# A change to a kernel

A Trainium2 kernel in Tile. Each change is traced through the code before it is run; then its result is given, and at the end why.

## The inputs

The reference program's inputs, by name, type and shape:

~~~text
x: float32 [16, 256, 256]
itok_B_0_6: int32 [16]
L0_cond_down_w: float32 [8, 256, 128]
L0_cond_down_b: float32 [8, 128]
L0_cond_up_w: float32 [8, 128, 256]
L0_cond_up_b: float32 [8, 256]
L0_cond_ln_g: float32 [8, 256]
L0_cond_ln_b: float32 [8, 256]
L0_ffn_gate_w: float32 [256, 8]
L0_ffn_gate_b: float32 [8]
L0_ffn_sh_w1: float32 [256, 1024]
L0_ffn_sh_b1: float32 [1024]
L0_ffn_sh_w2: float32 [1024, 256]
L0_ffn_sh_b2: float32 [256]
L0_ffn_ew1: float32 [8, 256, 1024]
L0_ffn_eb1: float32 [8, 1024]
L0_ffn_ew2: float32 [8, 1024, 256]
L0_ffn_eb2: float32 [8, 256]
~~~

## The kernel

This version passes the check below. Parts that the changes do not touch are left out, as marked.

~~~python
from contextlib import ExitStack, nullcontext
import concourse.bass as bass
import concourse.tile as tile
from concourse import mybir
from concourse.bass import ds
from concourse.masks import make_identity
from concourse._compat import with_exitstack
F32 = mybir.dt.float32
F16 = mybir.dt.float16
I32 = mybir.dt.int32
AF = mybir.ActivationFunctionType
ALU = mybir.AluOpType
AX = mybir.AxisListType
PSUM = bass.MemoryType.PSUM
DRAM = bass.MemoryType.DRAM
P = 128
NB = 16
S = 256
D = 256
FF = 1024
E = 8
NT = NB * S
NTILE = NT // P
NC = FF // P
KC = D // P
BLK = 256
NSTAT = 2
NFULL = 32 - NSTAT * E
STREAM = (0, (NFULL + 2) // 3, (NFULL + 2) // 3 + (NFULL + 1) // 3)
NHALF = 24
SURE = 5
TOP_AT = 18
# ... lines 33 to 39 stand in the diff
TG = 1024
P0_AT = 3
RATIO = 1.2
N_ACT = 10
N_TAB = 3
TINY = 75
N_AHEAD = 16
ALT = (3, 5, 7)
# ... lines 48 to 50 left out
POOLED = tuple(range(0, NB, 2))
# ... lines 52 to 56 left out
WCOLS = O_W2 + 2 * NC * D
TAILF = 11 + D
EXP_MASK = 0x7F800000
S_BITS = float((127 + 14 + 127) << 23)
R_BITS = float(14 << 23)
ROOT_S_BITS = float(204 << 23)
ROOT_R_BITS = float(50 << 23)
LN_EPS = 1e-5
RSQRT_SEED = float(0x5F3759DF)
@with_exitstack
def adapter_moe_kernel(
    ctx: ExitStack,
    tc: tile.TileContext,
    x: bass.AP,
    xT: bass.AP,
    ids: bass.AP,
    adp: bass.AP,
    rows: bass.AP,
    lngb: bass.AP,
    gate_w: bass.AP,
    gate_b: bass.AP,
    ew: bass.AP,
    eb2: bass.AP,
    sb2: bass.AP,
    out: bass.AP,
):
    nc = tc.nc
    keep = ctx.enter_context(tc.tile_pool(name="keep", bufs=1))
    hp = ctx.enter_context(tc.tile_pool(name="hp", bufs=2))
    dp = ctx.enter_context(tc.tile_pool(name="dp", bufs=1, space=DRAM))
    ps_a = ctx.enter_context(tc.tile_pool(name="ps_a", bufs=3, space=PSUM))
    ps_y = ctx.enter_context(tc.tile_pool(name="ps_y", bufs=1, space=PSUM))
    early = ctx.enter_context(ExitStack())
# ... lines 90 to 98 stand in the diff
    xlnT = const([P, NB, 2, KC, S], F16, "xlnT")
    wsh = const([P, WCOLS], F16, "wsh")
    tsh = const([P, 11], F32, "tsh")
    L = const([P, NTILE, E], F32, "L")
    oh = const([P, 2, NTILE, E], F32, "oh")
    m1 = const([P, NTILE], F32, "m1")
    sli = const([P, 2, NTILE], I32, "sli")
    tst = [const([P, TAILF], F32, f"tst{i}") for i in range(NBUF)]
    ident = const([P, P], F16, "ident")
    make_identity(nc, ident)
    def pow2_scales(m, s_bits, r_bits):
        n = m.shape[1]
        e = hp.tile([P, n], I32, tag=f"p2e{n}", name=f"p2e{n}")
        nc.vector.tensor_scalar(m, m, 1e-18, None, ALU.max)
        nc.vector.tensor_scalar(e, m.bitcast(I32), EXP_MASK, None, ALU.bitwise_and)
        nc.vector.tensor_scalar(s_bits.bitcast(I32), e, -1.0, S_BITS, ALU.mult, ALU.add)
        nc.vector.tensor_scalar(r_bits.bitcast(I32), e, R_BITS, None, ALU.subtract)
    def pow2_root_ops(v, s_bits, r_bits):
        n = v.shape[1]
        e = hp.tile([P, n], I32, tag=f"p2e{n}", name=f"p2e{n}")
        V = nc.vector
        return (
            lambda: V.tensor_scalar(v, v, 1e-36, None, ALU.max),
            lambda: V.tensor_scalar(
                e, v.bitcast(I32), 24, 23, ALU.logical_shift_right, ALU.logical_shift_left
            ),
            lambda: V.tensor_scalar(
                s_bits.bitcast(I32), e, -1.0, ROOT_S_BITS, ALU.mult, ALU.add
            ),
            lambda: V.tensor_scalar(r_bits.bitcast(I32), e, ROOT_R_BITS, None, ALU.add),
        )
    def pow2_root_scales(v, s_bits, r_bits):
        for f in pow2_root_ops(v, s_bits, r_bits):
            f()
    def allmax(dst, src):
        nc.gpsimd.partition_all_reduce(dst, src, P, bass.bass_isa.ReduceOp.max)
# ... lines 135 to 141 stand in the diff
    hbound = const([P, 1], F32, "hbound")
    mx = const([P, 2], F32, "mx")
    sx = const([P, 2], F32, "sx")
    rx = const([P, 2], F32, "rx")
    rlog = const([P, 1], F32, "rlog")
    gw = const([P, 2, KC, E], F16, "gw")
    def x_scales():
        nc.vector.tensor_reduce(amx0[:, 0:1], gb_t[:, 0:16], AX.X, ALU.max, apply_absolute_value=True)
        nc.vector.tensor_reduce(amx0[:, 1:2], gb_t[:, 16:32], AX.X, ALU.max, apply_absolute_value=True)
        nc.vector.tensor_reduce(amx0[:, 2:3], gw32, AX.XY, ALU.max, apply_absolute_value=True)
        allmax(amx, amx0)
        nc.vector.tensor_tensor(hbound, amx[:, 0:1], amx[:, 1:2], ALU.add)
        nc.vector.scalar_tensor_tensor(
            hbound, hbound, 2.0 * 256.0 * 256.0, hbound, ALU.mult, ALU.mult
        )
        nc.vector.tensor_scalar(mx[:, 0:1], amx[:, 0:1], 16.0, amx[:, 1:2], ALU.mult, ALU.add)
        nc.vector.tensor_copy(mx[:, 1:2], amx[:, 2:3])
        pow2_scales(mx, sx, rx)
        nc.vector.tensor_tensor(rlog, rx[:, 0:1], rx[:, 1:2], ALU.mult)
        nc.vector.tensor_scalar(gw[:, 0], gw32, sx[:, 1:2], None, ALU.mult)
        nc.vector.scalar_tensor_tensor(
            gw[:, 1], gw32, sx[:, 1:2], gw[:, 0], ALU.mult, ALU.subtract
        )
    pooled = []
    def anchor(ins):
        pooled[:] = [getattr(ins, "ins", ins)]
    def rsqrt(pool, r, var, n):
        V = nc.vector
        t = pool.tile([P, n], F32, tag=f"rs_t{n}", name="rs_t")
        a = pool.tile([P, n], F32, tag=f"rs_a{n}", name="rs_a")
        V.tensor_scalar(a, var, LN_EPS, None, ALU.add)
        yield
        V.tensor_scalar(
            r.bitcast(I32), a.bitcast(I32), -0.5, RSQRT_SEED, ALU.mult, ALU.add
        )
        yield
        for _ in range(3):
            V.scalar_tensor_tensor(t, r, -0.5, r, ALU.mult, ALU.mult)
            yield
            V.tensor_tensor(t, t, a, ALU.mult)
            yield
            V.scalar_tensor_tensor(r, t, 1.5, r, ALU.add, ALU.mult)
# ... lines 184 to 187 left out
    pyt = [ps_y.tile([P, 2, D], F32, tag=f"py{t}", name=f"py{t}") for t in range(2)]
# ... lines 189 to 191 left out
    def halves(w):
        return w[:, O_W1 : O_W1 + 2 * KC * FF], w[:, O_W2 : O_W2 + 2 * NC * D]
    def mlp_steps(xin, w, tail, evac, nt=2, act_hi=False, hh=None):
        n_tok = nt * P
        if hh is None:
            hh = hp.tile([P, 2, NC, BLK], F16, tag="hh", name="hh")
# ... lines 198 to 200 left out
        def g1(c):
# ... lines 202 to 215 left out
            nc.scalar.activation(
# ... lines 217 to 220 left out
                scale=tail[:, 8:9],
            )
            if c % 4 == 3:
                hi = hh[:, 0, c - 3 : c + 1, 0:n_tok]
                h4 = h32[:, :, 0:n_tok]
                if act_hi:
                    nc.scalar.activation(hi, h4, AF.Copy, scale=tail[:, 9:10])
                else:
                    nc.vector.tensor_scalar(hi, h4, tail[:, 9:10], None, ALU.mult)
                later.append(
                    lambda: nc.vector.scalar_tensor_tensor(
                        hh[:, 1, c - 3 : c + 1, 0:n_tok], h4, tail[:, 9:10], hi,
                        ALU.mult, ALU.subtract,
                    )
                )
        def g2(c):
# ... lines 237 to 240 left out
            q, t = c // 2 // nt * 2 + c % 2, c // 2 % nt
            seq = [
                (hl, wl, k)
                for k in range(q * 2, q * 2 + 2)
                for hl, wl in ((0, 0), (0, 1), (1, 0))
            ]
            for i, (hl, wl, k) in enumerate(seq):
                mm = nc.tensor.matmul(
                    py[t],
                    hh[:, hl, k, t * P : (t + 1) * P],
# ... lines 251 to 254 left out
                last_mm[:] = [getattr(mm, "ins", mm)]
            if q == 3 and c % 2:
                later.append(lambda: evac(t, py[t]))
        return g1, g2, nt
# ... lines 259 to 261 left out
    def settle(n):
        ins = None
        for f in later[:n]:
            ins = f()
            ins = getattr(ins, "ins", ins)
        del later[:n]
        return ins
    def unit_steps(unit):
        g1, g2, nt = unit
        prev, pn = pend.pop() if pend else (None, 0)
        pend.append((g2, nt))
# ... lines 273 to 284 left out
    def flush():
        g2, nt = pend.pop()
        settle(9)
        for c in range(4 * nt):
            g2(c)
        settle(9)
    def shared_unit(b, act_hi=False):
        def evac(t, py):
            dst = base[:, 2 * b + t, :]
            nc.vector.scalar_tensor_tensor(dst, py, tsh[:, 10:11], dst, ALU.mult, ALU.add)
        return mlp_steps(xlnT[:, b], halves(wsh), tsh, evac, act_hi=act_hi)
# ... lines 296 to 298 left out
    junk = [xlnT[:, NB - 2 : NB].rearrange("p b l k s -> p (b l k s)")]
    def alloc_wst(pool):
        i = len(wst)
        wst.append(pool.tile([P, WCOLS], F16, tag=f"wst{i}", name=f"wst{i}", bufs=1))
    def prep_half(e, h):
        n = 2056 - 8 * h
        if e in ALT:
            o = h * 2 * 2056
            t = xlnT.rearrange("p b l k s -> p (b l k s)")[:, o : o + 2 * n].bitcast(F32)
        else:
            t = wp.tile([P, 2056], F32, tag="wf", name="wf", bufs=2)
# ... lines 310 to 313 left out
    class Prep:
# ... lines 315 to 326 left out
        def bmax(self):
            nc.vector.tensor_reduce(
                self.m0[:, 1:2], self.wf[0][:, 2048:2056], AX.X, ALU.max,
# ... lines 330 to 333 left out
        def hscale_step(self, i):
            m = self.m
            if i == 0:
                nc.vector.scalar_tensor_tensor(
                    m[:, 1:2], m[:, 1:2], 2.0, m[:, 1:2], ALU.mult, ALU.mult
                )
            else:
                nc.vector.scalar_tensor_tensor(
                    m[:, 1:2], m[:, 0:1], hbound, m[:, 1:2], ALU.mult, ALU.add
# ... lines 343 to 350 left out
        def tail1(self, tl):
            nc.vector.tensor_copy(tl[:, 0:8], self.wf[0][:, 2048:2056])
            nc.vector.tensor_tensor(tl[:, 8:9], rx[:, 0:1], self.rc[:, 0:1], ALU.mult)
            nc.vector.tensor_copy(tl[:, 9:10], self.sc[:, 1:2])
        def tail2(self, tl):
            rc = self.rc
            ins = nc.vector.tensor_tensor(tl[:, 10:11], rc[:, 1:2], rc[:, 2:3], ALU.mult)
            return getattr(ins, "ins", ins)
# ... lines 359 to 373 left out
        def hi(self, h):
            w, o = self.weights(), (O_W1, O_W2)[h]
            n = 2048 // HIP
            for i in range(HIP):
                ins = nc.scalar.activation(
                    w[:, o + i * n : o + (i + 1) * n], self.wf[h][:, i * n : (i + 1) * n],
                    AF.Copy, scale=self.sc[:, 2 * h : 2 * h + 1],
                )
            return getattr(ins, "ins", ins)
        def lo_steps(self, h):
            w, o = self.weights(), (O_W1, O_W2)[h]
            n = 2048 // LOP
            for i in range(LOP):
                ins = nc.vector.scalar_tensor_tensor(
# ... lines 388 to 390 left out
                    ALU.mult, ALU.subtract,
                )
                yield getattr(ins, "ins", ins)
        def lo(self, h):
            return list(self.lo_steps(h))[-1]
        def split_steps(self):
            e, tail = self.e, tst[self.e % NBUF]
            nc.vector.tensor_copy(tail[:, 0:11], self.tl)
            nc.sync.dma_start(tail[:, 11 : 11 + D], eb2[e : e + 1, :].partition_broadcast(P))
# ... lines 400 to 407 left out
    def run(steps):
        for _ in steps:
# ... lines 410 to 414 left out
    def load_xT(ap, b):
        xTt = ap.tile([P, KC, S], F32, tag="xTt", name="xTt", bufs=4)
        nc.sync.dma_start(xTt, xT[b])
        return xTt
    def adapter_load(ap, b, early=None, xTt=None):
        xt = ap.tile([P, 2, D], F32, tag="xt", name="xt", bufs=6)
        nc.sync.dma_start(xt, x[b * S : (b + 1) * S, :].rearrange("(t p) d -> p t d", p=P))
        if xTt is None:
            xTt = load_xT(ap, b)
        if early is not None:
            early()
# ... lines 426 to 442 stand in the diff
                pz, wa[:, k * P : (k + 1) * P], xTt[:, k, :], start=k == 0, stop=k == KC - 1
            )
        zT = ap.tile([P, S], F32, tag="zT", name="zT")
        return zT, lambda: nc.scalar.activation(zT, pz, AF.Relu, bias=wa[:, 512:513])
    def adapter_up(loaded, zT):
        wa = loaded[2]
        py = ps_t.tile([P, 2, D], F32, tag="pt", name="pya")
        for t in range(2):
            nc.tensor.matmul(
                py[:, t, :], zT[:, t * P : (t + 1) * P], wa[:, 256:512], start=True, stop=True
            )
        return py
    def adapter_stats(ap, loads, pys):
        n = len(loads)
        st = ap.tile([P, 2 * n, 6], F32, tag=f"st{n}", name="st")
        mv = ap.tile([P, 2 * n, 2], F32, tag=f"mv{n}", name="mv")
        rstd = ap.tile([P, 2 * n], F32, tag=f"rstd{n}", name="rstd")
        for i in range(n):
            y = loads[i][0]
            nc.vector.tensor_tensor(y, pys[i], y, ALU.add)
            yield 600
            for t in range(2):
                nc.vector.bn_stats(st[:, 2 * i + t, :], y[:, t, :])
                yield 335
        for j in range(2 * n):
            nc.vector.bn_aggr(mv[:, j, :], st[:, j, :])
# ... lines 469 to 502 stand in the diff
        pt = ps_t.tile([P, 2, KC, S], F16, tag="pt", name="ptx")
        for t in range(2):
            for l in range(2):
# ... lines 506 to 512 stand in the diff
        return lambda: nc.scalar.activation(xlnT[:, b], pt, AF.Copy)
    turned = []
    def gate(b):
        pg = ps_t.tile([P, 2, E], F32, tag="pt", name="pg")
        for t in range(2):
            tok = slice(t * P, (t + 1) * P)
            seq = [(xl, wl, k) for k in range(KC) for xl, wl in ((0, 0), (0, 1), (1, 0))]
            for i, (xl, wl, k) in enumerate(seq):
                nc.tensor.matmul(
                    pg[:, t, :], xlnT[:, b, xl, k, tok], gw[:, wl, k, :],
                    start=i == 0, stop=i == len(seq) - 1,
                )
        return lambda: nc.vector.scalar_tensor_tensor(
            L[:, 2 * b : 2 * b + 2, :], pg, rlog,
            gateb_b.unsqueeze(1).broadcast_to([P, 2, E]), ALU.mult, ALU.add,
        )
    room = base[:, NTILE - 1, :].bitcast(I32)
    scratch = []
    def iota_f(n, name, base=0, step=1, cm=0, dt=F32):
        if dt is I32:
            ti = const([P, n], I32, name)
        else:
            o = sum(scratch)
            ti = room[:, o : o + n]
            scratch.append(n)
        nc.gpsimd.iota(ti, pattern=[[step, n]], base=base, channel_multiplier=cm)
        if dt is I32:
            return ti
        tf = const([P, n], dt, name)
# ... lines 542 to 551 stand in the diff
    nc.vector.memset(ones, 1.0)
    mc = const([P, len(GRPS) + 1, E], F16, "mc")
    nc.vector.memset(mc[:, 0, :], 0.0)
    def route_top(rp, g):
        V = nc.vector
        j0, GRP = G0[g], GRPS[g]
        TJ = [P, GRP, E]
        js = slice(j0, j0 + GRP)
        rev_b = rev8.unsqueeze(1).broadcast_to(TJ)
        def rt(shape, dt, name):
            return rp.tile(shape, dt, tag=name, name=name)
        def first_max(src, m, o):
            i = rt([P, GRP], F32, "imax")
            t = rt(TJ, F32, "fm")
            V.tensor_reduce(m, src, AX.X, ALU.max)
            yield
            V.tensor_tensor(t, src, m.unsqueeze(2).broadcast_to(TJ), ALU.is_ge)
            yield
            V.tensor_tensor(t, t, rev_b, ALU.mult)
            yield
            V.tensor_reduce(i, t, AX.X, ALU.max)
            yield
            V.tensor_tensor(o, rev_b, i.unsqueeze(2).broadcast_to(TJ), ALU.is_equal)
# ... lines 575 to 577 left out
        L2 = rt(TJ, F32, "L2")
        V.scalar_tensor_tensor(L2, oh[:, 0, js, :], -3.0e38, Lg, ALU.mult, ALU.add)
        yield
        m2 = rt([P, GRP], F32, "m2")
        yield from first_max(L2, m2, oh[:, 1, js, :])
        M = rt(TJ, F16, "M")
        V.tensor_tensor(M, oh[:, 0, js, :], oh[:, 1, js, :], ALU.add)
        yield
        ms = rt([P, E], F32, "ms")
        V.tensor_reduce(ms, M.rearrange("p j e -> p e j"), AX.X, ALU.add)
        yield
        V.tensor_tensor(mc[:, g + 1, :], mc[:, g, :], ms, ALU.add)
# ... lines 590 to 598 left out
    def route_slots(rp, g, M):
        V = nc.vector
        j0, GRP = G0[g], GRPS[g]
        TJ = [P, GRP, E]
        js = slice(j0, j0 + GRP)
        def rt(shape, dt, name):
            return rp.tile(shape, dt, tag=name, name=name)
        pr = ps_t.tile(TJ, F32, tag="pt", name="pr")
        nc.tensor.matmul(pr, ltri, M, start=True, stop=False)
        for j in range(GRP - 1):
            n = GRP - 1 - j
            nc.tensor.matmul(
                pr[:, j + 1 :, :], ones, M[:, j : j + 1, :].broadcast_to([P, n, E]),
                start=False, stop=False,
            )
        nc.tensor.matmul(
            pr, ones, mc[:, g : g + 1, :].broadcast_to(TJ), start=False, stop=True
        )
        slot = rt(TJ, F32, "slot")
        V.tensor_tensor(slot, pr, vbase.unsqueeze(1).broadcast_to(TJ), ALU.add)
        yield
        t2 = rt([P, 2, GRP, E], F32, "t2")
        V.tensor_tensor(
            t2, oh[:, :, js, :], slot.unsqueeze(1).broadcast_to([P, 2, GRP, E]), ALU.mult
        )
        yield
        sl = rt([P, 2, GRP], F32, "sl")
        V.tensor_reduce(sl, t2, AX.X, ALU.add)
        yield
# ... lines 628 to 643 stand in the diff
    def apart(group, ins):
        ins = getattr(ins, "ins", ins)
        tc.declare_no_dep(ins, group=group, reason="rows of the scatters differ")
        tc.add_to_no_dep_group(group, ins)
# ... lines 648 to 657 stand in the diff
    stat = const([P, 3], I32, "stat")
# ... lines 659 to 673 stand in the diff
    ident32 = const([P, P], F32, "ident32")
    nc.vector.tensor_copy(ident32, ident)
    counted = []
    def block_table(rp, ahead):
        V = nc.vector
        def rt(shape, dt, name):
            return rp.tile(shape, dt, tag=name, name=name)
        pc = ps_t.tile([P, E], F32, tag="pt", name="pc")
        mm = nc.tensor.matmul(pc, ones, mc[:, len(GRPS), :], start=True, stop=True)
        counted.append(getattr(mm, "ins", mm))
# ... lines 684 to 689 stand in the diff
        V.tensor_scalar(ni[:, 1, :], rest, 1, None, ALU.bitwise_and)
        V.tensor_tensor(ni[:, 0, :], rest, ni[:, 1, :], ALU.subtract)
        n = rt([P, 2, E], F32, "n")
        V.tensor_copy(n, ni)
        rb = rt([P, 2, E], F32, "rb")
        V.tensor_copy(rb[:, 0, :], rbase[:, 0, :])
        V.tensor_tensor(rb[:, 1, :], rbase[:, 1, :], rest, ALU.add)
        ea = rt([P, 2, E], F32, "ea")
        eb = rt([P, 2, E], F32, "eb")
        V.tensor_copy(ea, n)
        ends, dst = ea, eb
        for sh in (1, 2, 4):
            V.tensor_copy(dst[:, :, 0:sh], ends[:, :, 0:sh])
            V.tensor_tensor(dst[:, :, sh:], ends[:, :, sh:], ends[:, :, : E - sh], ALU.add)
            ends, dst = dst, ends
        odd0 = rt([P, 1], F32, "odd0")
        V.tensor_scalar(odd0, ends[:, 0, E - 1 : E], float(2 * NFULL), None, ALU.max)
        V.tensor_scalar(ends[:, 1, :], ends[:, 1, :], odd0, None, ALU.add)
        starts = rt([P, 2, E], F32, "starts")
        V.tensor_tensor(starts, ends, n, ALU.subtract)
# ... lines 710 to 742 stand in the diff
        )
        prev = rt([1, NFULL], I32, "prev")
        V.tensor_copy(prev[:, 1:], metaf[:, 0, 0 : NFULL - 1])
        for r, i in enumerate(STREAM):
            V.memset(prev[:, i : i + 1], E - 3 + r)
        V.tensor_tensor(metaf[:, 1, :], metaf[:, 0, :], prev, ALU.not_equal)
        V.tensor_scalar(metah, ei[:, POS_H:NPOS], E - 1, None, ALU.min)
        V.tensor_copy(used, ends[:, 1, E - 1 : E])
    w1t = const([P, NTILE], F32, "w1t")
    w2t = const([P, NTILE], F32, "w2t")
    def top2_weights(rp):
        V = nc.vector
        T8 = [P, NTILE, E]
        def rt(shape, name):
            return rp.tile(shape, F32, tag=name, name=name, bufs=1)
        tmp = rt(T8, "tmp")
        ex = rt(T8, "ex")
        V.tensor_tensor(tmp, L, m1.unsqueeze(2).broadcast_to(T8), ALU.subtract)
        nc.scalar.activation(ex, tmp, AF.Exp)
        rs = rt([P, NTILE], "rs")
        V.tensor_reduce(rs, ex, AX.X, ALU.add)
        V.reciprocal(rs, rs)
        pv = rt([P, 2, NTILE], "pv")
        for c in range(2):
            V.tensor_tensor(tmp, ex, oh[:, c], ALU.mult)
            V.tensor_reduce(pv[:, c, :], tmp, AX.X, ALU.add)
            V.tensor_tensor(pv[:, c, :], pv[:, c, :], rs, ALU.mult)
        den = rt([P, NTILE], "den")
        V.tensor_tensor(den, pv[:, 0, :], pv[:, 1, :], ALU.add)
        V.tensor_scalar(den, den, 1e-9, None, ALU.add)
        V.reciprocal(den, den)
        V.tensor_tensor(w1t, pv[:, 0, :], den, ALU.mult)
        V.tensor_tensor(w2t, pv[:, 1, :], den, ALU.mult)
    alloc_wst(keep)
# ... lines 777 to 784 stand in the diff
                    yield False
                yield True
        fillers = shared_steps()
        clock = {"pe": 0.0, "dve": 0.0, "tiny": 75.0}
        delayed = []
        def at(k, f):
            delayed.append([k, f])
# ... lines 792 to 796 left out
        def substep():
# ... lines 798 to 800 left out
            scatter_ids(SCAT)
# ... lines 802 to 810 left out
        def pe(ns, k=0):
            clock["pe"] += ns
            for _ in range(k):
                substep()
        def merge(*gens):
            res = [[] for _ in gens]
# ... lines 817 to 832 left out
        ld, hl, ys = {}, {}, {}
        with tc.manual_schedule(engines=ALLE | {ET.Pool}):
            nc.scalar.activation(warm, half, AF.Gelu_apprx_tanh)
            pw = ps_a.tile([P, BLK], F32, tag="pa", name="pw")
            for _ in range(N_WARM):
                nc.tensor.matmul(pw, ones, ones.unsqueeze(1).broadcast_to([P, 2, P]), start=True, stop=True)
            nc.sync.dma_start(ids_sb, ids)
            def first():
                nc.sync.dma_start(gb_t, lngb)
                nc.sync.dma_start(gw32, gate_w)
                xTs.append(load_xT(ap, 1))
            xTs = []
            ld[0] = adapter_load(ap, 0, first)
            wf = [prep_half(E, 0)]
            ld[1] = adapter_load(ap, 1, xTt=xTs[0])
            ld[2] = adapter_load(ap, 2)
# ... lines 849 to 855 stand in the diff
                f()
                return adapter_up(ld[b], z)
            def now(gen):
                return [v for v in gen if not (v is None or isinstance(v, int))]
            adapter_x(ap, ld[0])
            py = up(0)
            ps = Prep(E, wf)
# ... lines 863 to 866 left out
            def few(n):
                for _ in range(n):
# ... lines 869 to 882 left out
            hl[0] = adapter_hi(ap, 0)
            adapter_lo(0, hl[0])
            los = ps.lo_steps(0)
            next(los)
            copied = adapter_T(0, hl[0])()
            hi1 = getattr(copied, "ins", copied)
# ... lines 889 to 891 left out
        with (
            tc.manual_schedule(engines={ET.SP, ET.DVE, ET.Pool, ET.Activation}),
            tc.issue_after(hi1), tc.issue_after(turned[0]),
        ):
# ... lines 896 to 912 left out
            hl[1] = adapter_hi(ap, 1)
# ... lines 914 to 917 left out
            adapter_lo(1, hl[1])
# ... lines 919 to 927 left out
        with tc.manual_schedule(engines={ET.SP}):
            NP = NB // 2
            lev, pys, preps = [], first_py, None
            def rest(n):
                for _ in range(n):
# ... lines 933 to 947 left out
            def norm(bs, n):
                yield from rest(n)
                for i, b in enumerate(bs):
                    for j, ns in enumerate(adapter_ln(b, ys[b])):
                        yield ns
                        if i and j == 1:
                            hl[bs[0]] = adapter_hi(ap, bs[0])
                adapter_lo(bs[0], hl[bs[0]])
                yield 663
                hl[bs[1]] = adapter_hi(ap, bs[1])
                yield from rest(3)
                adapter_lo(bs[1], hl[bs[1]])
                yield 663
            def prep_calls():
                for _ in range(3):
# ... lines 963 to 965 left out
            def step(p):
# ... lines 967 to 975 left out
                if p == 1:
                    at(1, adapter_T(1, hl[1]))
# ... lines 978 to 1000 left out
                if p - 1 < NP:
                    ds_ = []
                    if p > 1:
                        for b in (2 * p - 2, 2 * p - 1):
                            ds_.append(at(1, adapter_T(b, hl[b])))
# ... lines 1006 to 1014 left out
            with tc.issue_after(last[0]), tc.issue_after(pooled[0]), tc.issue_after(hi1), tc.issue_after(turned[0]):
                for p in range(1, 4):
                    step(p)
            for p in range(4, NP + 3):
                step(p)
            while delayed:
                substep()
# ... lines 1022 to 1037 stand in the diff
        store_split(0)
        block_table(rp, ahead)
        nxt = Prep(2, prep_load(2))
        store_split(1)
        run(nxt.steps())
        store_split(2)
# ... lines 1044 to 1050 stand in the diff
        return dict(nt=2, pos=POS_F + 2 * i, ring=(E + d) % NBUF, meta=i)
    NS = NSTAT * E
    for s in range(NS):
        units.append(dict(nt=2, pos=2 * s, ring=s // NSTAT % NBUF, meta=None))
    for d in range(NFULL):
        units.append(full_unit(d))
        if d in HALF_AT:
            j = HALF_AT.index(d)
            units.append(dict(nt=1, pos=POS_H + j, ring=None, meta=j))
    NU = len(units)
    at_h = [s for s, u in enumerate(units) if u["nt"] == 1]
# ... lines 1062 to 1080 stand in the diff
        if u["nt"] == 2:
            e = nc.sync.value_load(metaf[0:1, 0, j : j + 1], min_val=0, max_val=E - 1)
            chg = nc.sync.value_load(metaf[0:1, 1, j : j + 1], min_val=0, max_val=1)
            kw = dict(cond=chg, cond_hint=False)
            u["w"], u["tail"] = halves(wst[u["ring"]]), tst[u["ring"]]
        else:
            e = nc.sync.value_load(metah[0:1, j : j + 1], min_val=0, max_val=E - 1)
            u["w"] = [
                wp.tile([P, 2056], F32, tag="wf", name="wf", bufs=2)[:, 0:2048].bitcast(F16)
                for _ in range(2)
            ]
            u["tail"] = cp.tile([P, TAILF], F32, tag="tsth", name="tsth", bufs=1)
        src = scr[ds(e, 1)].rearrange("o p f -> (o p) f")
# ... lines 1094 to 1107 stand in the diff
            ysb = cp.tile([P, D], F32, tag="ysb", name="ysb", bufs=4)
            with tc.issue_after(scaled[0]) if static else nullcontext():
                ins = nc.vector.scalar_tensor_tensor(
# ... lines 1111 to 1120 stand in the diff
            apart("ysc", ins)
# ... lines 1122 to 1128 stand in the diff
        for c in range(NC):
            g1(c)
            settle(9)
        for c in range(4):
            g2(c)
        settle(9)
    def combine_load(g):
        if g < NBUF:
# ... lines 1137 to 1147 stand in the diff
        j0 = 2 * b % (TG // P)
# ... lines 1149 to 1155 stand in the diff
                    nc.vector.scalar_tensor_tensor(
                        base[:, j, :], y, w[:, j : j + 1], base[:, j, :], ALU.mult, ALU.add
# ... lines 1158 to 1164 stand in the diff
            base[:, 2 * b : 2 * b + 2, :],
        )
    def add_x(b):
        xr = xlnT[:, 2 + b % 2].rearrange("p l k s -> p (l k s)").bitcast(F32)
        xr = xr.rearrange("p (t d) -> p t d", t=2)
        nc.sync.dma_start(xr, x[b * S : (b + 1) * S, :].rearrange("(t p) d -> p t d", p=P))
        bb = base[:, 2 * b : 2 * b + 2, :]
        nc.gpsimd.tensor_tensor(bb, bb, xr, ALU.add)
        nc.gpsimd.tensor_tensor(bb, bb, sb2_b.unsqueeze(1).broadcast_to([P, 2, D]), ALU.add)
    early.close()
    ps_c = ctx.enter_context(tc.tile_pool(name="ps_c", bufs=1, space=PSUM))
# ... lines 1176 to 1183 stand in the diff
            u["w"], u["tail"] = halves(wst[u["ring"]]), tst[u["ring"]]
# ... lines 1185 to 1192 stand in the diff
            if s < NS:
                e, r = s // NSTAT + 2, s % NSTAT
                if 2 < e < E:
                    if r == 0:
                        if e + 1 < E:
                            wf = prep_load(e + 1)
                        run(nxt.split_steps())
                        store_split(e)
                    elif e + 1 < E:
                        nxt = Prep(e + 1, wf)
                        run(nxt.scale_steps())
            if NS <= s + 2 < NU and units[s + 2]["nt"] == 2:
                block_weights(units[s + 2])
            if s in HLOAD:
                block_weights(HLOAD[s])
            if s == TOP_AT:
# ... lines 1209 to 1216 stand in the diff
            for j in range(SURE, SURE + 2):
                extra_half(j)
            with tc.If(count > 2 * NFULL + SURE + 2):
                for j in range(SURE + 2, NHALF):
                    extra_half(j)
        whole_unit()
        yl = {g: combine_load(g) for g in range(NT // TG)}
        for _ in fillers:
            pass
        for b in range(NB - 1):
            combine(b, yl[b * S // TG])
            store(b)
        combine(NB - 1, yl[NT // TG - 1])
        flush()
        store(NB - 1)
def _layout(i):
# ... lines 1233 to 1237 left out
    adp = np.concatenate([wd, a[pre + "up_w"], a[pre + "down_b"][:, :, None]], axis=2)
    rows = np.concatenate([a[pre + "up_b"], a[pre + "ln_g"], a[pre + "ln_b"]], axis=1)
    lngb = np.concatenate(
        [a[pre + "ln_g"].reshape(P, 16), a[pre + "ln_b"].reshape(P, 16)], axis=1
# ... lines 1242 to 1246 left out
    ew = np.concatenate(
        [
            w1.reshape(n, KC, P, NC, P).transpose(0, 2, 3, 1, 4).reshape(n, P, KC * FF),
            b1.reshape(n, NC, P).transpose(0, 2, 1),
            w2.reshape(n, NC, P, D).transpose(0, 2, 1, 3).reshape(n, P, NC * D),
        ],
        axis=2,
    )
    return {
        "x": x.reshape(NT, D),
        "xT": x.reshape(NB, S, KC, P).transpose(0, 3, 2, 1),
        "ids": a["itok_B_0_6"].reshape(1, NB),
        "adp": adp,
        "rows": rows,
# ... lines 1261 to 1265 left out
        "sb2": a[ffn + "sh_b2"].reshape(1, D),
    }
def kernel(**inputs):
# ... lines 1269 to 1283 left out
    args.append(nc.dram_tensor("out_0_dram", (NT, D), F32, kind="ExternalOutput").ap())
# ... lines 1285 to 1287 left out
    return r.results[0]["out_0_dram"].reshape(NB, S, D)
~~~

## The check

Each version is built for the chip and then run in the instruction-level simulator with its race detector on. The run must end, and the outputs must be finite and agree with the reference within bounds. A version can fail by a data race, a semaphore race, a deadlock, NaN or inf, wrong values, a read of memory that it has not written, or a refusal by the build. The simulator fills memory that was never written with NaN and refuses most reads of bytes that still belong to an earlier tile. Tile gives a tile its slot at its first write; tiles of one tag take their slots in the order in which the code first writes them, while other ready work may be reordered; a deadlock over slots is found when the kernel is built.

## Change 1, to the kernel above

~~~diff
--- before.py
+++ after.py
@@ -33,7 +33,11 @@
 POS_F = 2 * NSTAT * E
 POS_H = POS_F + 2 * NFULL
 NPOS = POS_H + NHALF
-NV = E * NT + (NPOS - POS_F) * P
+ESH = 6
+EBLK = 1 << ESH
+NULLB = E * EBLK
+NV = (NULLB + 1) * P
+PW = 544
 NBUF = 3
 GRPS = (4, 4, 4, 4, 4, 4, 4, 4)
 G0 = tuple(sum(GRPS[:g]) for g in range(len(GRPS) + 1))
@@ -90,9 +94,8 @@
     ps_t = early.enter_context(tc.tile_pool(name="ps_t", bufs=3, space=PSUM))
     scr = dp.tile([E, P, WCOLS], F16, tag="scr", name="scr")
     scrt = dp.tile([E, P, TAILF], F32, tag="scrt", name="scrt")
-    xrow = dp.tile([NT, 2 * D], F16, tag="xrow", name="xrow")
-    idx = dp.tile([NV, 1], I32, tag="idx", name="idx")
-    yrow = dp.tile([2 * NT + NV, D], F32, tag="yrow", name="yrow")
+    xslot = dp.tile([NV, PW], F16, tag="xslot", name="xslot")
+    yrow = dp.tile([2 * NT + (E + 1) * P, D], F32, tag="yrow", name="yrow")
     def const(shape, dt, name):
         return keep.tile(shape, dt, tag=name, name=name)
     base = const([P, NTILE, D], F32, "base")
@@ -135,7 +138,6 @@
     ids_sb = const([1, NB], I32, "ids_sb")
     gw32 = const([P, KC, E], F32, "gw32")
     gb_t = const([P, 32], F32, "gb_t")
-    sb2_b = const([P, D], F32, "sb2_b")
     gateb_b = const([P, E], F32, "gateb_b")
     amx0 = const([P, 3], F32, "amx0")
     amx = const([P, 3], F32, "amx")
@@ -426,17 +428,20 @@
         pid = nc.sync.value_load(ids_sb[0:1, b : b + 1], min_val=0, max_val=7)
         wa = ap.tile([P, 513], F32, tag="wa", name="wa", bufs=4)
         nc.sync.dma_start(wa, adp[ds(pid, 1)].rearrange("o p f -> (o p) f"))
-        rw = ap.tile([P, 3, D], F32, tag="rw", name="rw", bufs=6)
+        ub = ap.tile([P, 1, D], F32, tag="ub", name="ub", bufs=2)
+        row = rows[ds(pid, 1), :]
+        nc.sync.dma_start(ub[:, 0, :], row[:, 0:D].partition_broadcast(P))
+        rw = ap.tile([P, 2, D], F32, tag="rw", name="rw", bufs=6)
         nc.sync.dma_start(
-            rw.rearrange("p r d -> p (r d)"), rows[ds(pid, 1), :].partition_broadcast(P)
+            rw.rearrange("p r d -> p (r d)"), row[:, D : 3 * D].partition_broadcast(P)
         )
-        return xt, xTt, wa, rw
+        return xt, xTt, wa, rw, ub
     def adapter_x(ap, loaded):
-        y, xTt, wa, rw = loaded
-        anchor(nc.gpsimd.tensor_tensor(y, y, rw[:, 0:1, :].broadcast_to([P, 2, D]), ALU.add))
+        y, xTt, wa, rw, ub = loaded
+        anchor(nc.gpsimd.tensor_tensor(y, y, ub.broadcast_to([P, 2, D]), ALU.add))
         return y, xTt, wa, rw
     def adapter_z(ap, loaded):
-        y, xTt, wa, rw = loaded
+        y, xTt, wa, rw = loaded[:4]
         pz = ps_t.tile([P, S], F32, tag="pt", name="pz")
         for k in range(KC):
             nc.tensor.matmul(
@@ -469,34 +474,36 @@
             yield
         yield from rsqrt(ap, rstd, mv[:, :, 1], 2 * n)
         for i in range(n):
-            y, xTt, wa, rw = loads[i]
+            y, xTt, wa, rw = loads[i][:4]
             yield (rw, y, mv[:, 2 * i : 2 * i + 2, :], rstd[:, 2 * i : 2 * i + 2])
     def adapter_ln(b, st):
         rw, y, mv, rstd = st
         xn = base[:, 2 * b : 2 * b + 2, :]
         for t in range(2):
             nc.vector.scalar_tensor_tensor(
-                y[:, t, :], y[:, t, :], mv[:, t, 0:1], rw[:, 1, :], ALU.subtract, ALU.mult
+                y[:, t, :], y[:, t, :], mv[:, t, 0:1], rw[:, 0, :], ALU.subtract, ALU.mult
             )
             yield 396
         for t in range(2):
             nc.vector.scalar_tensor_tensor(
-                xn[:, t, :], y[:, t, :], rstd[:, t : t + 1], rw[:, 2, :], ALU.mult, ALU.add
+                xn[:, t, :], y[:, t, :], rstd[:, t : t + 1], rw[:, 1, :], ALU.mult, ALU.add
             )
             yield 396
+    pay = {}
+    def payload(ap, b):
+        g = b // 2
+        if g not in pay:
+            pay[g] = ap.tile([P, 4, PW], F16, tag="pay", name="pay", bufs=3)
+        return pay[g][:, 2 * (b % 2) : 2 * (b % 2) + 2, :]
     def adapter_hi(ap, b):
-        hl = ap.tile([P, 2, 2, D], F16, tag="hl", name="hl")
+        hl = payload(ap, b)
         xn = base[:, 2 * b : 2 * b + 2, :]
-        nc.scalar.activation(hl[:, :, 0, :], xn, AF.Copy, scale=sx[:, 0:1])
+        nc.scalar.activation(hl[:, :, 0:D], xn, AF.Copy, scale=sx[:, 0:1])
         return hl
     def adapter_lo(b, hl):
         xn = base[:, 2 * b : 2 * b + 2, :]
         ins = nc.vector.scalar_tensor_tensor(
-            hl[:, :, 1, :], xn, sx[:, 0:1], hl[:, :, 0, :], ALU.mult, ALU.subtract
-        )
-        nc.sync.dma_start(
-            xrow[b * S : (b + 1) * S, :].rearrange("(t p) f -> p t f", p=P),
-            hl.rearrange("p t l d -> p t (l d)"),
+            hl[:, :, D : 2 * D], xn, sx[:, 0:1], hl[:, :, 0:D], ALU.mult, ALU.subtract
         )
         return getattr(ins, "ins", ins)
     def adapter_T(b, hl):
@@ -506,7 +513,7 @@
                 for k in range(KC):
                     ins = nc.tensor.transpose(
                         pt[:, l, k, t * P : (t + 1) * P],
-                        hl[:, t, l, k * P : (k + 1) * P],
+                        hl[:, t, l * D + k * P : l * D + (k + 1) * P],
                         ident,
                     )
         turned[:] = [getattr(ins, "ins", ins)]
@@ -542,10 +549,10 @@
         nc.vector.tensor_copy(tf, ti)
         return tf
     rev8 = iota_f(E, "rev8", base=E, step=-1)
-    vbase = iota_f(E, "vbase", step=NT)
+    vbase = iota_f(E, "vbase", step=EBLK * P)
     iota128 = iota_f(P, "iota128", dt=F16)
     iota_p = iota_f(1, "iota_p", cm=1)
-    tokid = iota_f(2 * NTILE, "tokid", step=P, cm=1, dt=I32)
+    padbase = iota_f(E, "padbase", step=EBLK * P, cm=1)
     ltri = const([P, P], F16, "ltri")
     nc.vector.tensor_scalar(ltri, iota128, iota_p, None, ALU.is_gt)
     ones = const([P, P], F16, "ones")
@@ -628,16 +635,24 @@
         ins = V.tensor_copy(sli[:, :, js], sl)
         routed[:] = [getattr(ins, "ins", ins)]
         yield
-        todo.extend((c, j) for j in range(j0, j0 + GRP) for c in range(2))
+        todo.extend((c, j) for c in range(2) for j in range(j0, j0 + GRP))
     todo = []
     def scatter_ids(n):
         for _ in range(min(n, len(todo))):
             c, j = todo.pop(0)
+            rows = pay[j // 4]
             with tc.issue_after(pooled[0]):
+                if j % 4 == 0:
+                    nc.gpsimd.iota(
+                        rows[:, :, 2 * D : PW].bitcast(I32),
+                        pattern=[[2 * P, 4], [0, (PW - 2 * D) // 2]],
+                        base=2 * P * j + c,
+                        channel_multiplier=2,
+                    )
                 ins = nc.gpsimd.indirect_dma_start(
-                    out=idx[:, :],
+                    out=xslot[:, :],
                     out_offset=bass.IndirectOffsetOnAxis(ap=sli[:, c, j : j + 1], axis=0),
-                    in_=tokid[:, c * NTILE + j : c * NTILE + j + 1],
+                    in_=rows[:, j % 4, :],
                     in_offset=None,
                 )
             apart("isc", ins)
@@ -648,10 +663,8 @@
     metaf = const([1, 2, NFULL], I32, "metaf")
     metah = const([1, NHALF], I32, "metah")
     used = const([P, 1], I32, "used")
-    itab = const([P, NPOS], I32, "itab")
-    gtab = const([P, NPOS], I32, "gtab")
-    NTH = NT // P
-    PAD = E * NTH
+    rowt = const([1, NPOS], I32, "rowt")
+    PAD = NULLB
     pos = const([P, 1], F32, "pos")
     nc.vector.tensor_scalar(pos, iota_p, float(POS_F), None, ALU.subtract)
     urow = const([P, 1], F32, "urow")
@@ -659,15 +672,20 @@
     statf = const([P, 3], F32, "statf")
     nc.gpsimd.iota(stat[:, 0:1], pattern=[[1, 1]], base=0, channel_multiplier=1)
     nc.vector.tensor_scalar(
-        stat[:, 1:2], stat[:, 0:1], NSTAT, 5, ALU.logical_shift_right, ALU.logical_shift_left
+        stat[:, 1:2], stat[:, 0:1], NSTAT, ESH, ALU.logical_shift_right, ALU.logical_shift_left
     )
     nc.vector.tensor_scalar(stat[:, 2:3], stat[:, 0:1], 2 * NSTAT - 1, None, ALU.bitwise_and)
     nc.vector.tensor_copy(statf, stat)
     nc.vector.tensor_tensor(urow, statf[:, 1:2], statf[:, 2:3], ALU.add)
+    statk = const([P, 1], F32, "statk")
+    nc.vector.tensor_copy(statk, statf[:, 2:3])
+    mine = const([P, E], F32, "mine")
+    nc.vector.tensor_scalar(mine, vbase, 1.0 / P, statf[:, 1:2], ALU.mult, ALU.is_equal)
     dynp = const([P, 1], F32, "dynp")
     nc.vector.tensor_scalar(dynp, pos, 0.0, None, ALU.is_ge)
     nc.vector.tensor_scalar(statf[:, 0:1], pos, float(PAD), urow, ALU.add, ALU.subtract)
     nc.vector.scalar_tensor_tensor(urow, statf[:, 0:1], dynp, urow, ALU.mult, ALU.add)
+    nc.vector.tensor_scalar(mine, mine, float(2 * NULLB), None, ALU.mult)
     rbase = const([P, 2, E], F32, "rbase")
     nc.vector.tensor_scalar(rbase[:, 0, :], vbase, 1.0 / P, float(2 * NSTAT - PAD), ALU.mult, ALU.add)
     nc.vector.tensor_scalar(rbase[:, 1, :], vbase, 1.0 / P, float(2 * NSTAT - 1 - PAD), ALU.mult, ALU.add)
@@ -684,6 +702,22 @@
         nh = rt([P, E], I32, "nh")
         V.tensor_scalar(nh, pc, float(P - 1), None, ALU.add)
         V.tensor_scalar(nh, nh, 7, None, ALU.logical_shift_right)
+        nhf = rt([P, E], F32, "nhf")
+        V.tensor_copy(nhf, nh)
+        none = rt([P, 1], F32, "none")
+        V.scalar_tensor_tensor(nhf, nhf, statk, mine, ALU.is_le, ALU.mult)
+        V.tensor_reduce(none, nhf, AX.X, ALU.add)
+        V.tensor_tensor(none, none, urow, ALU.add)
+        padi = rt([P, E], I32, "padi")
+        V.tensor_tensor(padi, pc, padbase, ALU.add)
+        for e in range(E):
+            ins = nc.gpsimd.indirect_dma_start(
+                out=xslot[:, :],
+                out_offset=bass.IndirectOffsetOnAxis(ap=padi[:, e : e + 1], axis=0),
+                in_=padrow,
+                in_offset=None,
+            )
+            apart("isc", ins)
         rest = rt([P, E], I32, "rest")
         V.tensor_scalar(rest, nh, 2 * NSTAT, 0, ALU.subtract, ALU.max)
         ni = rt([P, 2, E], I32, "ni")
@@ -710,33 +744,19 @@
         V.tensor_tensor(rb, rb, starts, ALU.subtract)
         sel = rt([P, 2, E], F32, "sel")
         row = rt([P, 1], F32, "row")
-        rowi = rt([P, 1], I32, "rowi")
         V.scalar_tensor_tensor(sel, starts, pos, rb, ALU.is_le, ALU.mult)
         V.scalar_tensor_tensor(rb, ends, pos, sel, ALU.is_gt, ALU.mult)
         V.tensor_reduce(row, rb, AX.XY, ALU.add)
-        V.tensor_scalar(row, row, urow, float(NV // P - 1), ALU.add, ALU.min)
-        V.tensor_copy(rowi, row)
-        itT = rt([P, P], I32, "itT")
-        nc.gpsimd.indirect_dma_start(
-            out=itT[0:NPOS, :],
-            out_offset=None,
-            in_=idx.rearrange("(r c) o -> r (c o)", c=P),
-            in_offset=bass.IndirectOffsetOnAxis(ap=rowi[0:NPOS, 0:1], axis=0),
-        )
-        itf = rt([P, P], F32, "itf")
-        V.tensor_copy(itf[0:NPOS, :], itT[0:NPOS, :])
+        V.tensor_scalar(row, row, none, float(NULLB), ALU.add, ALU.min)
         with tc.issue_after(counted[0]):
             ahead()
-        pi = ps_t.tile([P, P], F32, tag="pt", name="pi")
         pr = ps_t.tile([1, P], F32, tag="pt", name="prow")
         with tc.issue_after(last_mm[0]):
-            nc.tensor.transpose(pi[:, 0:NPOS], itf[0:NPOS, :], ident32[0:NPOS, 0:NPOS])
             nc.tensor.transpose(pr, row, ident32)
-        V.tensor_copy(itab, pi[:, 0:NPOS])
-        V.tensor_scalar(gtab, itab, NT - 1, None, ALU.bitwise_and)
         ei = rt([1, P], I32, "ei")
         V.tensor_copy(ei, pr)
-        V.tensor_scalar(ei, ei, 5, None, ALU.logical_shift_right)
+        V.tensor_copy(rowt, ei[:, 0:NPOS])
+        V.tensor_scalar(ei, ei, ESH, None, ALU.logical_shift_right)
         V.tensor_scalar(
             metaf[:, 0, :], ei[:, POS_F:POS_H].rearrange("o (i c) -> o i c", c=2)[:, :, 0],
             E - 1, None, ALU.min,
@@ -777,8 +797,6 @@
     wp = ctx.enter_context(tc.tile_pool(name="wp", bufs=2))
     rp = ctx.enter_context(tc.tile_pool(name="rp", bufs=1))
     with tc.tile_pool(name="ap", bufs=2) as ap:
-        fill = xlnT[:, NB - 3].rearrange("p l k s -> p (l k s)").bitcast(I32)[:, 0 : NV // P]
-        nc.gpsimd.iota(fill, pattern=[[1, NV // P]], base=2 * NT, channel_multiplier=NV // P)
         def shared_steps():
             for b in range(NB):
                 for _ in unit_steps(shared_unit(b, act_hi=b < N_ACT or b >= ACT_T)):
@@ -849,7 +867,6 @@
             wf.append(prep_half(E, 1))
             nc.sync.dma_start(gateb_b, gate_b.partition_broadcast(P))
             ld[3] = adapter_load(ap, 3)
-            nc.sync.dma_start(idx.rearrange("(p c) o -> p (c o)", p=P), fill)
             x_scales()
             def up(b):
                 z, f = adapter_z(ap, ld[b])
@@ -1022,16 +1039,24 @@
             if preps is not None:
                 run(preps)
             scatter_ids(99)
-            nc.sync.dma_start(sb2_b, sb2.partition_broadcast(P))
     cp = ctx.enter_context(tc.tile_pool(name="cp", bufs=3))
     alloc_wst(cp)
     alloc_wst(cp)
+    sb2_b = cp.tile([P, D], F32, tag="sb2_b", name="sb2_b", bufs=1)
+    padrow = cp.tile([P, PW], F16, tag="padrow", name="padrow", bufs=1)
     hhx = cp.tile([P, 2, NC, P], F16, tag="hhx", name="hhx", bufs=1)
     junk[0] = hhx.rearrange("p l c s -> p (l c s)")
     def ahead():
         for _ in range(N_AHEAD):
             next(fillers)
     with tc.manual_schedule(engines={ET.SP}):
+        nc.gpsimd.memset(padrow[:, 0 : 2 * D], 0.0)
+        nc.gpsimd.iota(
+            padrow[:, 2 * D : PW].bitcast(I32), pattern=[[0, (PW - 2 * D) // 2]],
+            base=2 * NT, channel_multiplier=1,
+        )
+        nc.sync.dma_start(xslot[NULLB * P : NV, :], padrow)
+        nc.sync.dma_start(sb2_b, sb2.partition_broadcast(P))
         wf = prep_load(1)
         with tc.issue_after(routed[0]):
             run(Prep(1, wf).steps())
@@ -1044,7 +1069,6 @@
     with tc.issue_after(counted[0]):
         for _ in range(N_TAB):
             whole_unit()
-    last_gather = []
     units = []
     def full_unit(d):
         i = STREAM[d % 3] + d // 3
@@ -1062,19 +1086,6 @@
     HLOAD = {
         max(NS - 2, (at_h[i - 1] if i else 0) + 2): units[h] for i, h in enumerate(at_h)
     }
-    def block_gather(u):
-        nt = u["nt"]
-        xg = cp.tile([P, 2, 2 * D], F16, tag="xg", name="xg", bufs=3)
-        for t in range(nt):
-            q = u["pos"] + t
-            ins = nc.gpsimd.indirect_dma_start(
-                out=xg[:, t, :],
-                out_offset=None,
-                in_=xrow[:, :],
-                in_offset=bass.IndirectOffsetOnAxis(ap=gtab[:, q : q + 1], axis=0),
-            )
-        last_gather[:] = [getattr(ins, "ins", ins)]
-        u["xg"] = xg
     def block_weights(u):
         j = u["meta"]
         kw = {}
@@ -1094,14 +1105,21 @@
         nc.sync.dma_start(u["tail"], scrt[ds(e, 1)].rearrange("o p f -> (o p) f"), **kw)
         for w, lo in zip(u["w"], (O_W1, O_W2)):
             nc.sync.dma_start(w, src[:, lo : lo + 4096], **kw)
+    blocks = xslot.rearrange("(r c) f -> r c f", c=P)
     def block_T(u):
         xgT = cp.tile([P, 2, KC, BLK], F16, tag="xgT", name="xgT", bufs=3)
+        ids = cp.tile([P, 2, 2], F16, tag="idt", name="idt", bufs=4)
         for t in range(u["nt"]):
+            q = u["pos"] + t
+            r = nc.sync.value_load(rowt[0:1, q : q + 1], min_val=0, max_val=NULLB)
+            src = blocks[ds(r, 1)].rearrange("o c f -> (o c) f")
             nc.sync.dma_start_transpose(
                 out=xgT[:, :, :, t * P : (t + 1) * P].rearrange("p l k s -> p (l k) s"),
-                in_=u["xg"][:, t, :],
+                in_=src[:, 0 : 2 * D],
             )
+            nc.sync.dma_start(ids[:, t, :], src[:, 2 * D : 2 * D + 2])
         u["xgT"] = xgT
+        u["ids"] = ids
     def block_unit(u, hh=None):
         nt, tail, static = u["nt"], u["tail"], u["meta"] is None
         def evac(t, py):
@@ -1111,10 +1129,9 @@
                     ysb, py, tail[:, 10:11], tail[:, 11 : 11 + D], ALU.mult, ALU.add
                 )
             evacuated[:] = [getattr(ins, "ins", ins)]
-            q = u["pos"] + t
             ins = nc.gpsimd.indirect_dma_start(
                 out=yrow[:, :],
-                out_offset=bass.IndirectOffsetOnAxis(ap=itab[:, q : q + 1], axis=0),
+                out_offset=bass.IndirectOffsetOnAxis(ap=u["ids"][:, t, :].bitcast(I32), axis=0),
                 in_=ysb,
                 in_offset=None,
             )
@@ -1122,7 +1139,6 @@
         return mlp_steps(u["xgT"], u["w"], tail, evac, nt, hh=hh)
     def extra_half(j):
         u = dict(nt=1, pos=POS_H + j, ring=None, meta=j)
-        block_gather(u)
         block_weights(u)
         block_T(u)
         g1, g2, _ = block_unit(u, hhx)
@@ -1137,11 +1153,12 @@
             yl = wst[g]
         else:
             yl = xlnT[:, 0:8].rearrange("p b l k s -> p (b l k s)")
-        yl = yl.bitcast(F32).rearrange("p (c j d) -> p c j d", c=2, d=D)
-        for c in range(2):
-            r0 = c * NT + g * TG
+        yl = yl.bitcast(F32).rearrange("p (j c d) -> p j c d", c=2, d=D)
+        for h in range(2):
+            r0 = 2 * (g * TG + h * TG // 2)
             nc.sync.dma_start(
-                yl[:, c], yrow[r0 : r0 + TG, :].rearrange("(j p) d -> p j d", p=P)
+                yl[:, 4 * h : 4 * h + 4].rearrange("p j c d -> p j (c d)"),
+                yrow[r0 : r0 + TG, :].rearrange("(j p c) d -> p j (c d)", p=P, c=2),
             )
         return yl
     def combine(b, yl):
@@ -1149,7 +1166,7 @@
         for t in range(2):
             j = 2 * b + t
             for c, w in ((0, w1t), (1, w2t)):
-                y = yl[:, c, j0 + t, :]
+                y = yl[:, j0 + t, c, :]
                 if c == 1 and b in POOLED:
                     nc.scalar.activation(y, y, AF.Copy, scale=w[:, j : j + 1])
                 else:
@@ -1158,7 +1175,7 @@
                     )
         if b in POOLED:
             bb = base[:, 2 * b : 2 * b + 2, :]
-            nc.gpsimd.tensor_tensor(bb, bb, yl[:, 1, j0 : j0 + 2, :], ALU.add)
+            nc.gpsimd.tensor_tensor(bb, bb, yl[:, j0 : j0 + 2, 1, :], ALU.add)
     def store(b):
         nc.sync.dma_start(
             out[b * S : (b + 1) * S, :].rearrange("(t p) d -> p t d", p=P),
@@ -1176,8 +1193,6 @@
     spots[:] = [(ps_a, "pa")] * 3 + [(ps_c, "pc")]
     py2[1] = [ps_c.tile([P, D], F32, tag=f"pz{t}", name=f"pz{t}") for t in range(2)]
     with tc.manual_schedule(engines={ET.SP}):
-        for u in units[:3]:
-            block_gather(u)
         nxt = Prep(3, prep_load(3))
         run(nxt.scale_steps())
         for u in units[:NS]:
@@ -1185,8 +1200,6 @@
         block_T(units[0])
         block_T(units[1])
         for s, u in enumerate(units):
-            if s + 3 < NU:
-                block_gather(units[s + 3])
             for n, _ in enumerate(unit_steps(block_unit(u))):
                 if n == 6 and s + 2 < NU:
                     block_T(units[s + 2])
@@ -1209,8 +1222,7 @@
                 with tc.issue_after(evacuated[0]):
                     top2_weights(cp)
             if TOP_AT < s <= TOP_AT + NB:
-                with tc.issue_after(last_gather[0]):
-                    add_x(s - TOP_AT - 1)
+                add_x(s - TOP_AT - 1)
         settle(9)
         count = nc.values_load(used[0:1, 0:1], min_val=0, max_val=2 * NFULL + NHALF)
         with tc.If(count > 2 * NFULL + SURE):
~~~

### Trace

1. The diff, hunk by hunk.
 - Constants: `ESH=6`, `EBLK=64`, `NULLB=512`, `NV=65664`, `PW=544`.
 - DRAM: `xrow` and `idx` go, `xslot [NV,544]` F16 comes, `yrow` has 8192+1152 rows.
 - `sb2_b` moves from `keep` to `cp`.
 - Adapter: `ub` (bufs=2) for the bias row, `rw` becomes `[P,2,D]`, tag `pay` (bufs=3) replaces `hl`, and the DMA to `xrow` goes.
 - `adapter_T`: new index into the payload.
 - Iota tables: `vbase` step 8192, `padbase` replaces `tokid`.
 - Scatter: order c-major, one iota per group and c, rows of 544 go to `xslot`.
 - Tables: `rowt`, `statk`, `mine`, `none`, `padi`; `itab` and `gtab` go.
 - `fill` and its DMA go; `padrow` comes.
 - `block_gather` goes. `block_T` now loads `rowt`, transposes from DRAM and fills tag `idt` (bufs=4).
 - `evac` takes its scatter offsets from `u["ids"]`.
 - Combine: `yrow` is read as (token, c). `add_x` loses its order edge.

2. Slot numbers. Expert e starts at e\*8192. At most 4096 tokens choose one expert, and pads reach at most count+127 = 4223, below 8192. The last expert ends below 65536, and block 512 occupies rows 65536..65663, the last of `xslot`. In bounds, and exact in fp32.

3. Row table, three kinds of position.
 - p=5 (static, e=1, k=1): `stat[:,1]` = (5>>2)<<6 = 64, `urow`=65. `mine` is 1024 in column 1 only. If nh[1] <= 1, `none` = 1024+65 and the min gives 512; else 65.
 - p=32: `dynp`=1 and `urow` = 0+512. A hit adds e\*64+4-512-start, giving e\*64+4+(pos-start).
 - p=87 with no hit: 512+55, clamped to 512.

 `ei>>6` gives e, and 8 for the null block, clamped to 7. NPOS = 32+32+24 = 88 fits `rowt`. `V.tensor_tensor(padi, pc, padbase, ALU.add)` has one PSUM input, on VectorE. Correct.

4. Are all bytes of a read block written? The last block of an expert ends at or before count+127, and the eight pad scatters write count..count+127 in full rows. A count that is a multiple of 128 leaves nh blocks, all real. The null block is written by `nc.sync.dma_start(xslot[NULLB * P : NV, :], padrow)`. In a payload row, columns 0:256 come from `adapter_hi`, 256:512 from `adapter_lo`, 512:544 from the iota. No gap.

5. Ids. For j=4, c=1 the iota gives 2\*128\*(4+jj)+1+2p, that is 2\*token+1. Combine reads `"(j p c) d -> p j (c d)"` from 2\*(g\*1024+h\*512), the same numbering. The c=1 iota overwrites bytes that the c=0 scatters read; it is not in group `isc`, so that order is still tracked.

6. Lifetime of `pay`. Group 3's first write needs group 0's slot, freed by group 0's eight scatters. They depend on routing of batches 0 and 1 and on an `adapter_x` add, neither of which needs group 3's payload. `scatter_ids(99)` stands inside the `ap` block, so no reader outlives the pool. No cycle appears in the printed lines.

7. Pad ids. `padrow` is filled with base 2\*NT and channel multiplier 1, for every expert and for the null block alike. So several blocks scatter into `yrow` rows 8192..8319, and `apart("ysc", ins)` removes the order between those scatters. The Trainium skill's DMA page says two DMAs are not ordered by their queue. These rows are never read, so values are safe, but two unordered writes of the same bytes are possible. The earlier code gave each pad its own row. This remains a possible race.

8. Operands. The transpose is issued from SP with an SBUF destination, 2-byte elements and 128 rows, which the Trainium skill's DMA page allows. `ids[:, t, :]` is 4 bytes, bitcast to one I32 per partition, as a scatter offset needs. `padrow` columns 512:544 make 16 I32. All legal.

9. How long does a slot of `idt` stay in use in the main loop? `ids = cp.tile([P, 2, 2], F16, tag="idt", name="idt", bufs=4)` is first written in `block_T`. Its last reader is the scatter in `evac`, which `g2` queues. `unit_steps` does `prev, pn = pend.pop()` and `pend.append((g2, nt))`, so unit s's `g2` and `evac` come during unit s+1. At n == 6 of unit s, `block_T(units[s + 2])` needs the slot of unit s-2, whose evac came with unit s-1. Units s-1, s, s+1 and s+2 hold four slots. Exactly enough here.

10. After the loop. Let F be the last unit. Nothing printed after its `unit_steps` pops `pend`: `settle(9)` only runs what is already in `later`. F's `g2` stays in `pend` through both `tc.If` blocks. It is popped only by `whole_unit()` behind them, whose shared units run through `unit_steps`; `extra_half` calls its own `g1` and `g2` and never touches `pend`. So F's scatter, reading F's `ids`, stands in the code after the If.

11. Slots inside the If. At entry the four are F-3, F-2, F-1, F.
 - `extra_half(5)` writes `idt` and takes F-3's.
 - `extra_half(6)` takes F-2's.
 - `extra_half(7)`, in the inner If, takes F-1's, freed by `settle(9)`.
 - `extra_half(8)` needs F's.

 F's slot is released only after F's scatter, which stands behind the If. Could that work move ahead? An If is scheduled as one unit, with nothing outside interleaved, and tiles of a tag are first written in code order. F's evac first writes its `ysb` tile behind those of the block, so F's release waits for the If to end, and the If cannot be placed without the release. The range runs to `NHALF`=24, so `extra_half(8)` is always traced whatever `count` is at run time.

12. Did the earlier code have this cycle? It took F's offsets from `itab`, a `keep` tile with no rotating slot. `xg` and `xgT` are read only before or during F's `g1`, already done. `hh` is avoided through `hhx`, and a full unit's tail lies in `tst`. The new `idt` is the only rotating tile that F's deferred evac reads.

13. Weighing. The cycle over `idt` is independent of data and schedule and appears while the kernel is built, before any run could show the shared pad rows of step 7. The row arithmetic, coverage and ids hold. The forecast is a slot deadlock at build, with `extra_half(8)` waiting for the slot that F still holds.

Verdict before the run: it deadlocks (chance of passing: 6 in 100).

### Result

The version deadlocked.

~~~text
DeadlockException: Deadlock detected!
Tile idt_9556 (needed by I-9539, BassTileConditionalBlock from kernel.py::1228) is waiting for a slot of tag 'idt' (without tag= or offset=, a tile's tag is its name) of pool 'cp' (bufs=4); only 1 of that tag's slots is held (by idt_9173), but this control-flow block can't start until as many are free as its body uses.
If the tiles on a line above must be live at the same time, raise bufs= for their tag or give some of them another tag.
  line 1297, in kernel: with _tile.TileContext(nc) as tc:
~~~

## Trying a fix

Step 11 found it. `idt_9173` is likely F's `ids`, the 1 held slot of 4. The message places the shortage at the start of conditional I-9539, not at `extra_half(8)`. Its body needs the slots free, so it wants a tag that no deferred evac holds.

~~~diff
--- before.py
+++ after.py
@@ -1107,7 +1107,7 @@
             nc.sync.dma_start(w, src[:, lo : lo + 4096], **kw)
     blocks = xslot.rearrange("(r c) f -> r c f", c=P)
-    def block_T(u):
+    def block_T(u, tag="idt", bufs=4):
         xgT = cp.tile([P, 2, KC, BLK], F16, tag="xgT", name="xgT", bufs=3)
-        ids = cp.tile([P, 2, 2], F16, tag="idt", name="idt", bufs=4)
+        ids = cp.tile([P, 2, 2], F16, tag=tag, name=tag, bufs=bufs)
         for t in range(u["nt"]):
             q = u["pos"] + t
@@ -1141,5 +1141,5 @@
         u = dict(nt=1, pos=POS_H + j, ring=None, meta=j)
         block_weights(u)
-        block_T(u)
+        block_T(u, "idtx", 1)
         g1, g2, _ = block_unit(u, hhx)
         for c in range(NC):
~~~

Inside the conditionals only `idtx` is used, and each `extra_half` scatters before the next one starts, so one slot suffices and F may keep its `idt` slot until the deferred work runs. The new slot holds 8 bytes, padded to 32 per partition, which should fit. The larger risk is step 7: blocks sharing pad rows of `yrow` scatter without order, and the deadlock hid any race report. Passing is somewhat likelier than not. Chance of passing: 62 in 100.

The patched version failed with a data race.

~~~text
RaceCondition: Single-core race (core 0)
WRITE(yrow_75) without proper synchronization with prior op WRITE(yrow_75) that updates DMASW5_49 to 224, but this WRITE only waited on DMASW5_49 >= 208. Both are SDMA packets (numbered per (queue, engine) ring, over the whole run, in the order their producers registered them): prior is packet #109 on SWDGE queue 0 (qPoolDynamic) engine 1; current is packet #110 on SWDGE queue 0 (qPoolDynamic) engine 8: different SDMA engines of one queue, and nothing but a waited semaphore orders packets across engines. Remedy: wait the earlier DMA's semaphore before issuing the later one, or keep every packe [cut]
[cut]
~~~

### A second try, on top of the first

The first fault is gone: the build ended, and the run now shows the race that the deadlock hid, the one step 7 raised. Packet 109 (engine 1) and packet 110 (engine 8) both write `yrow_75`. The later write waited for `DMASW5_49` to reach 208, while the earlier one raises it to 224. The change gives every pad id the value 2*NT+p through `padrow`, for all eight experts and for the null block, so several scatters of `evac` may name rows 8192..8319. Yet `apart("ysc", ins)` still declares that their rows differ, which was true when each pad slot had its own id. A repair can give distinct rows per position or bring the order back. Position offsets would add vector work on every id tile; dropping the false declaration lets Tile order the scatters.

~~~diff
--- before.py
+++ after.py
@@ -1136,5 +1136,4 @@
                 in_offset=None,
             )
-            apart("ysc", ins)
         return mlp_steps(u["xgT"], u["w"], tail, evac, nt, hh=hh)
     def extra_half(j):
~~~

Each scatter into `yrow` now waits for the full count of the one before, so shared pad rows have one writer at a time. Real rows and values stay as they were. The `isc` scatters keep their declaration: payload and pad slots are disjoint by steps 2 and 4. New edges run only from earlier to later scatters, also into the conditionals; no slot cycle should arise here. A wrong value or a race elsewhere may still be hidden. Chance of passing: 80 in 100.

The patched version passed the check.

The run confirms that the conditional blocks now build with `idtx`, and that ordering the `yrow` scatters ends the reported race; it did not touch a chip. The patch cures both faults, yet adds more order than needed: scatters to distinct real rows now wait too, so their overlap is given up. Alternatively, pad rows could be distinct per position. That `idt_9173` is F's `ids` stays an inference: the deadlock message gives the tile's name but not its unit. The printed part of the race message names the tensor but no rows; that the shared rows are pad rows follows from the code, where every real row has its own id.

## Why change 1 failed

The deciding rule comes from the message: a conditional block "can't start until as many are free as its body uses". The body calls `extra_half(j)` for j = 5 to 23, 19 tiles over four slots, so even one slot held from outside stops it. Before the change the scatter offsets lay in `itab`, a `keep` tile without rotating slots.

The second fault has its own rule: `apart` may remove the order between scatters only while their rows differ. DMA packets on different engines have no order of themselves; a waited semaphore gives it. The old `fill` gave every slot of `idx` its own id from 2\*NT up, so pads had distinct `yrow` rows. The shared `padrow` ids broke that while the declaration stayed. That no code reads those rows keeps the values right, but it does not order the writes.

On a chip. The build stops while the instructions are being ordered, so no program exists and nothing reaches a chip.

The trace in hindsight. The forecast of a slot deadlock was right. Step 10, the deferred `g2` behind the If, decided it, with step 11's held slot. Step 7's possible race was real: it showed once the deadlock was gone.

False:
- Step 13, "`extra_half(8)` waiting for the slot": the whole block I-9539 waits to start, with one slot held. Step 11's "`extra_half(8)` needs F's" falls with it: the block asks for its slots before it starts, and the hand-out by rotation is a guess. Step 11's "At entry the four are F-3, F-2, F-1, F" is false if it means held slots: the message shows one slot held.
- Step 12, "only rotating tile that F's deferred evac reads": the scatter also has `in_=ysb`, `bufs=4`, though that evac writes it itself.
- Step 10, "Nothing printed after", is false only when taken literally: `flush()`, called behind the If, also does `pend.pop()`. Up to the end of the If it holds in the printed lines.

Step 12's full last unit rests on `HALF_AT`, steps 9 and 10 on part of `unit_steps`, and step 10 also on the body of `whole_unit`, all left out. Step 6's pacing also rests on left-out lines, but the patched version leaves `pay` as it was and passes, so no cycle over that tag stops the build.

To carry over. When a change moves an operand of deferred work from a fixed tile to a rotating tag, check whether a `tc.If` standing between the tile's first write and that work allocates the same tag: by the message, the block needs as many free slots as its body uses before it starts. When a change alters the rows that scatters name, check again every declaration that those rows differ.
